# A change to a kernel

A Trainium2 kernel in raw Bass. Each change is traced through the code before it is run; then its result is given, and at the end why.

## The inputs

From the reference program:

~~~python
kernel_name = 'mk_flamingo_gated_d4_seqx_r8_9e8736'
~~~

The reference program's inputs, by name, type and shape:

~~~text
x: float32 [16, 64, 128]
ctx_1024: float32 [16, 64, 128]
itok_BxS_8_8191: int32 [16, 64]
itok_BxS2_1_8191: int32 [16, 64]
mask_BxSxS2_if1: int32 [16, 64, 64]
mask_BxS2_bk0: bool [16, 64]
g_xattn: float32 [4]
g_ffn: float32 [4]
L0_xattn_W: float32 [128, 256]
L0_xattn_b: float32 [128]
L0_ffn_Wq: float32 [128, 256]
L0_ffn_bq: float32 [256]
L0_ffn_bn_gamma: float32 [32]
L0_ffn_bn_beta: float32 [32]
L0_ffn_sub_key0: float32 [32, 16]
L0_ffn_sub_key1: float32 [32, 16]
L0_ffn_expert_down: float32 [128, 128]
L0_ffn_expert_up: float32 [128, 128]
L1_xattn_W_q: float32 [128, 128]
L1_xattn_W_k: float32 [128, 128]
L1_xattn_W_v: float32 [128, 128]
L1_xattn_W_o: float32 [128, 128]
L1_ffn_rW1: float32 [64, 128]
L1_ffn_rb1: float32 [64]
L1_ffn_ln_g: float32 [64]
L1_ffn_ln_b: float32 [64]
L1_ffn_rW2: float32 [8, 64]
L1_ffn_rb2: float32 [8]
L1_ffn_qW: float32 [8, 128, 128]
L1_ffn_qb: float32 [8, 128]
L1_ffn_kW: float32 [8, 128, 128]
L1_ffn_kb: float32 [8, 128]
L1_ffn_vW: float32 [8, 128, 128]
L1_ffn_vb: float32 [8, 128]
L1_ffn_oW: float32 [8, 128, 128]
L1_ffn_ob: float32 [8, 128]
L2_xattn_Wq: float32 [128, 128]
L2_xattn_Wk: float32 [128, 128]
L2_xattn_Wv: float32 [128, 128]
L2_xattn_Wo: float32 [128, 128]
L2_ffn_gate_w: float32 [16, 128]
L2_ffn_w1: float32 [16, 64, 128]
L2_ffn_w3: float32 [16, 64, 128]
L2_ffn_w2: float32 [16, 128, 64]
L2_ffn_sw1: float32 [64, 128]
L2_ffn_sw3: float32 [64, 128]
L2_ffn_sw2: float32 [128, 64]
L3_xattn_ln_x_g: float32 [128]
L3_xattn_ln_x_b: float32 [128]
L3_xattn_ln_l_g: float32 [128]
L3_xattn_ln_l_b: float32 [128]
L3_xattn_q_gamma: float32 [64]
L3_xattn_k_gamma: float32 [64]
L3_xattn_W_q: float32 [128, 128]
L3_xattn_W_kv: float32 [128, 256]
L3_xattn_W_out: float32 [128, 128]
L3_xattn_b_out: float32 [128]
L3_ffn_fast_b: float32 [16, 16]
L3_ffn_w_fc: float32 [512, 128]
L3_ffn_w_proj: float32 [128, 512]
L3_ffn_u: float32 [512, 16]
L3_ffn_v: float32 [16, 128]
L3_ffn_gate: float32 []
~~~

## The kernel

This version passes the check below. Parts that the changes do not touch are left out, as marked.

~~~python
from contextlib import ExitStack
import numpy as np
import concourse.bass as bass
from concourse import mybir
F32 = mybir.dt.float32
I32 = mybir.dt.int32
BF16 = mybir.dt.bfloat16
ACT = mybir.ActivationFunctionType
ALU = mybir.AluOpType
AX = mybir.AxisListType
P = 128
BATCH, SEQ, DIM = 16, 64, 128
TOKENS = BATCH * SEQ
TILES = TOKENS // P
HEADS, HEAD_DIM = 16, 8
HALF = 512
PK_HEADS, PK_KEYS, PK_TOP = 8, 32, 4
PK_EXPERTS = 128
PK_GROUPS = 2 * PK_HEADS
PK_FAR = PK_EXPERTS // PK_KEYS
# ... lines 21 to 26 left out
CHUNKS = HIDDEN // P
EPS = 1e-5
MASKED = -1e30
# ... lines 30 to 33 left out
POOL_HEADS = 12
# ... lines 35 to 58 left out
def build(nc, d_x, d_ctx, d_ctxt, d_pack, d_gates, d_qpos, d_kpos, d_mask, d_keep, d_out):
    ctx = ExitStack()
    with ctx:
        def sb(name, cols, dt=F32):
            return ctx.enter_context(nc.sbuf_tensor(name, [P, cols], dt))
        def sem(name):
            return ctx.enter_context(nc.semaphore(name))
        bank = [ctx.enter_context(nc.psum_tensor(f"bank{i}", [P, HALF], F32)) for i in range(8)]
        pack = sb("pack", PACK_COLS)
        def W(name, a=0, n=None, rows=P):
            at, width = OFFSET[name]
            return pack[0:rows, at + a:at + a + (width if n is None else n)]
        X = sb("X", TOKENS)
        H = sb("H", TOKENS)
        HT = sb("HT", TOKENS)
        CT = sb("ctxT", TOKENS)
        KBD = sb("KBD", RING_K * 2 * HEADS * SEQ)
        SCR = sb("scratch", 16384)
        VM = sb("VM", RING_V * 2 * PAIRS_H * V_COLS)
        QT = sb("QT", RING_Q * P)
        KT = sb("KT", RING_Q * P)
        PB = sb("probs", 2 * HEADS * SEQ)
        PTB = sb("probsT", 2 * HEADS * SEQ)
        OTB = sb("heads_outT", 2 * P)
        gates_in = sb("gates_in", 8)
        gate = sb("gate", 8)
# ... lines 85 to 90 left out
        qposf = sb("qposf", TILES)
        kpos = PB[:, 0:TILES * SEQ].bitcast(I32)
        mask = PB[:, TILES * SEQ:2 * TILES * SEQ].bitcast(I32)
        ND = QT[:, 0:TILES * SEQ]
        MADD = QT[:, TILES * SEQ:2 * TILES * SEQ]
        small = sb("small", 512)
# ... lines 97 to 101 left out
        Xt = X[:, :].rearrange("p (t d) -> p t d", t=TILES)
# ... lines 103 to 108 left out
        ident = W("ident")
# ... lines 110 to 116 left out
        own_vector = sem("own_vector")
        gate_ready = sem("gate_ready")
# ... lines 119 to 126 left out
        class Order:
            def __init__(self, eng, own):
                self.eng, self.sem, self.n = eng, own, 0
            def mark(self, ins):
                ins.then_inc(self.sem, 1)
                self.n += 1
            def settle(self):
                self.eng.wait_ge(self.sem, self.n)
            def link(self, ins):
                self.mark(ins)
                self.settle()
# ... lines 138 to 141 left out
        def norm_vector(v, order, src, dst, n, meanwhile=None):
# ... lines 143 to 151 left out
            for j in range(2):
                v.wait_ge(std_ready, 2 * n + j + 1)
                order.link(v.reciprocal(rstd[:, 4 * j:4 * j + 4], rstd[:, 4 * j:4 * j + 4]))
                for t in range(4 * j, 4 * j + 4):
                    v.tensor_scalar(dst(t), src(t), MV[:, t, 0:1], rstd[:, t:t + 1], ALU.subtract, ALU.mult)\
# ... lines 157 to 162 left out
        def turn_tensor(pe, src, norm_n, banks=(0, 1)):
            for t in range(TILES):
                pe.wait_ge(normed, TILES * norm_n + t + 1)
                ins = pe.transpose(bank[banks[t // 4]][:, P * (t % 4):P * (t % 4) + P], src(t), ident)
                if t % 4 == 3:
                    ins.then_inc(turned, 1)
        def turn_scalar(a, n, banks=(0, 1)):
            for j in range(2):
                a.wait_ge(turned, 2 * n + j + 1)
                a.copy(HT[:, HALF * j:HALF * j + HALF], bank[banks[j]][:, :]).then_inc(ht_ready, 1)
        def x_tile(t):
            return Xt[:, t, :]
        def h_tile(t):
            return Ht[:, t, :]
        def ht(t, n=1):
            return HT[:, P * t:P * (t + n)]
        def add_to_x(v, k, half, src):
            xs = X[:, HALF * half:HALF * half + HALF]
            return v.scalar_tensor_tensor(xs, src, gate[:, k:k + 1], xs, ALU.mult, ALU.add)
        CS = small[:, 0:BATCH]
        CSB = SCR[:, 0:TOKENS]
        def l0x_vector(v, o):
            v.wait_ge(in_x, 16)
            norm_vector(v, o, x_tile, h_tile, 0, meanwhile=lambda: context_mean_vector(v, o))
            v.wait_ge(gate_ready, 1)
            for j in range(2):
                v.wait_ge(l0_out, j + 1)
                add_to_x(v, 0, j, bank[2 + j][:, :])
        def context_mean_vector(v, o):
            v.wait_ge(in_ctx, 16)
            o.link(v.tensor_reduce(CS, CT[:, :].rearrange("p (b s) -> p b s", b=BATCH), AX.X, ALU.add))
            v.tensor_scalar(CSB.rearrange("p (b s) -> p b s", b=BATCH),
                            CS[:, :, None].to_broadcast([P, BATCH, SEQ]), 1.0 / SEQ, None, ALU.mult)\
                .then_inc(ctx_mean, 1)
        def four_rows(pe, k, name, width=P, n=4):
            row = W("rows", row_at[name], width, rows=1)[:, None, :].to_broadcast([1, n, width])
# ... lines 199 to 207 left out
                pe.matmul(bank[2 + t // 4][:, P * (t % 4):P * (t % 4) + P], CSB[:, P * t:P * t + P], W("w2t"),
                          start=False, stop=False)
            for t in range(TILES):
                pe.wait_ge(ht_ready, t // 4 + 1)
                ins = pe.matmul(bank[2 + t // 4][:, P * (t % 4):P * (t % 4) + P], ht(t), W("w1t"),
                                start=False, stop=(t % 4 == 3))
                if t % 4 == 3:
                    ins.then_inc(l0_out, 1)
# ... lines 216 to 238 stand in the diff
        pk_q, pk_qa = sem("pk_q"), sem("pk_qa")
# ... lines 240 to 258 stand in the diff
        def l0f_spread_keys_vector(v, o):
            v.wait_ge(pk_keyr, 1)
            o.link(v.reciprocal(knorm, knorm))
            shape = [P, 4, 2 * PK_KEYS]
            v.tensor_tensor(keybd.rearrange("p (h k) -> p h k", h=4), W("pk_keys").rearrange("p (h k) -> p h k", h=4),
                            knorm[:, None, :].to_broadcast(shape), ALU.mult).then_inc(pk_keys, 1)
        def l0f_vector(v, o):
            norm_vector(v, o, x_tile, h_tile, 1, meanwhile=lambda: l0f_ahead_vector(v, o))
# ... lines 267 to 269 left out
            for a_ in range(2):
                for j in range(2):
                    v.wait_ge(pk_qa, 2 * a_ + j + 1)
                    o.mark(v.bn_stats(st[:, 2 * a_ + j, :], qa[:, a_, HALF * j:HALF * j + HALF]))
            o.settle()
            for a_ in range(2):
                o.mark(v.bn_aggr(agg[:, a_, :], st[:, 2 * a_:2 * a_ + 2, :].rearrange("p a c -> p (a c)")))
            o.settle()
            msq = pkst[:, 28:30]
            o.link(v.tensor_tensor(msq, agg[:, :, 0], agg[:, :, 0], ALU.mult))
            v.tensor_tensor(agg[:, :, 1], agg[:, :, 1], msq, ALU.add).then_inc(pk_rowstat, 1)
            v.wait_ge(pk_stat, 1)
# ... lines 282 to 285 left out
            o.link(v.tensor_tensor(qvar, stat[:, 1:2], mean2, ALU.subtract))
            v.tensor_scalar(pkst[:, 34:35], qvar, EPS, None, ALU.add).then_inc(pk_qvar, 1)
            v.wait_ge(pk_qrstd, 1)
            scale, shift = pkst[:, 36:37], pkst[:, 37:38]
            o.link(v.reciprocal(pkst[:, 35:36], pkst[:, 35:36]))
            o.link(v.tensor_tensor(scale, pkst[:, 35:36], W("pk_gamma"), ALU.mult))
            o.link(v.tensor_tensor(pkst[:, 38:39], stat[:, 0:1], scale, ALU.mult))
            o.link(v.tensor_tensor(shift, W("pk_beta"), pkst[:, 38:39], ALU.subtract))
            for a_ in range(2):
                v.tensor_scalar(qn[:, a_, :], qa[:, a_, :], scale, shift, ALU.mult, ALU.add).then_inc(pk_qn, 1)
            l0f_spread_keys_vector(v, o)
            v.wait_ge(pk_norm2, 1)
# ... lines 298 to 349 stand in the diff
            for a_ in range(2):
                for j in range(2):
# ... lines 352 to 357 stand in the diff
            for a_ in range(2):
                ins = pe.matmul(bank[2][:, 0:2], W("pk_mean"), agg[:, a_, :], start=(a_ == 0), stop=(a_ == 1))
            ins.then_inc(pk_stat, 1)
            for a_ in range(2):
                pe.wait_ge(pk_sq, a_ + 1)
            for j in range(2):
                for a_ in range(2):
                    at = 64 * j + 32 * a_
                    ins = pe.matmul(bank[3][at:at + 32, :], W("pk_group"), sq[:, a_, HALF * j:HALF * j + HALF],
                                    start=True, stop=True)
            ins.then_inc(pk_norm2, 1)
            pe.wait_ge(pk_qvar, 1)
            pe.wait_ge(pk_n2, 1)
            for c in range(4):
                ins = pe.transpose(bank[2][:, P * c:P * c + P], n2[:, P * c:P * c + P], ident)
# ... lines 373 to 403 stand in the diff
            for a_ in range(2):
                for j in range(2):
# ... lines 406 to 447 stand in the diff
        a_t, a_r = sem("a_t"), sem("a_r")
        a_norm = [sem("a_norm_pool"), sem("a_norm_vector")]
# ... lines 450 to 456 stand in the diff
            def __init__(self, first, gate_k, wq, wk, wv, wo, rope=False, biased=False, keys=None):
                self.first, self.n, self.gate_k = first, TILES, gate_k
                self.wq, self.wk, self.wv, self.wo = wq, wk, wv, wo
                self.rope, self.biased, self.keys = rope, biased, keys
        spread_keys = SCR[:, 0:8192].rearrange("p (u b h k) -> p u b h k", u=RING_K, b=2, h=HEADS)
        cross1 = Attention(0, 2, "a1_q", "a1_k", "a1_v", "a1_o", biased=True, keys=spread_keys)
        cross2 = Attention(TILES, 4, None, None, "a2_v", "a2_o", rope=True, keys=KBDu)
        bias1 = KBD[:, :].rearrange("p (t h k) -> p t h k", t=TILES, h=HEADS)
        S_BANK, PT_BANK, O_BANK, PJ_BANK, Y_BANK = (0, 1), (2, 3), 4, (5, 6), 7
        def attend_tensor(pe, A):
            for s in range(A.n + lead_out + 1):
                i = s - lead_t
                if 0 <= i < A.n:
                    g = A.first + i
                    for half in range(2):
# ... lines 472 to 474 left out
                        for j in range(4):
                            at = 1024 * (g % 2) + HALF * half + P * j
                            ins = pe.transpose(bank[PT_BANK[half]][:, P * j:P * j + P], PB[:, at:at + P], ident)
                        ins.then_inc(a_t, 1)
                i = s - lead_s
                if 0 <= i < A.n:
                    g = A.first + i
# ... lines 482 to 488 left out
                    for half in range(2):
                        if g > 0:
                            pe.wait_ge(a_sub, 2 * (g - 1) + half + 1)
                        if A.biased:
                            pe.matmul(bank[S_BANK[half]][:, :], ident,
                                      bias1[:, i, 8 * half:8 * half + 8, :].rearrange("p h k -> p (h k)"),
# ... lines 495 to 502 left out
                if 0 <= i < A.n:
                    g = A.first + i
# ... lines 505 to 509 left out
                    for b in range(2):
                        for j in (0, 2, 4, 6, 1, 3, 5, 7):
                            at = 1024 * (g % 2) + P * j + SEQ * b
                            ins = pe.matmul(bank[O_BANK][V_COLS * (j // 2):V_COLS * (j // 2 + 1), SEQ * b:SEQ * b + SEQ],
                                            VMu[:, g % RING_V, b, j, :], PTB[:, at:at + SEQ],
# ... lines 515 to 517 left out
                if i < A.n:
                    g, t = A.first + i, i
# ... lines 520 to 540 left out
        def attend_scalar(a, A):
            for s in range(A.n + lead_pv + 1):
                i = s - 1
                if 0 <= i < A.n:
# ... lines 545 to 547 left out
                    if not A.rope:
# ... lines 549 to 552 left out
                        a.mul(QT[:, q0:q0 + P], pj[:, P:2 * P], SCALE8).then_inc(a_q, 1)
# ... lines 554 to 573 left out
                if 0 <= i < A.n:
                    g = A.first + i
                    for half in range(2):
# ... lines 577 to 580 left out
                        a.copy(PTB[:, at:at + HALF], bank[PT_BANK[half]][:, :]).then_inc(a_pt[half], 1)
# ... lines 582 to 589 left out
                if 0 <= i < A.n:
                    g = A.first + i
                    for half in range(2):
                        a.wait_ge(a_sub, 2 * g + half + 1)
                        at = 1024 * (g % 2) + HALF * half
                        a.activation(PB[:, at:at + HALF], PB[:, at:at + HALF], ACT.Exp).then_inc(a_exp, 1)
        def attend_vector(v, o, A):
            for s in range(lead_s, A.n + lead_out + 2):
                i = s - lead_n
                if 0 <= i < A.n:
# ... lines 600 to 608 left out
                    for half in range(2):
                        v.wait_ge(a_sum, 2 * g + half + 1)
                        if A.biased:
                            o.link(v.tensor_scalar(sums[half], sums[half], 1.0, None, ALU.add))
                        v.reciprocal(sums[half], sums[half]).then_inc(a_inv, 1)
# ... lines 614 to 616 left out
                    v.scalar_tensor_tensor(probs[:, 8:16], probs[:, 8:16], gated,
                                           sums[1][:, :, None].to_broadcast([P, 8, SEQ]), ALU.mult, ALU.mult)\
                        .then_inc(a_norm[1], 1)
                i = s - lead_out - 1
                if 0 <= i < A.n:
                    g, t = A.first + i, i
                    v.wait_ge(a_out, g + 1)
                    v.scalar_tensor_tensor(Xt[:, t, :], bank[Y_BANK][:, 0:P], gate[:, A.gate_k:A.gate_k + 1],
                                           Xt[:, t, :], ALU.mult, ALU.add).then_inc(a_x, 1)
                i = s - lead_s
                if 0 <= i < A.n:
                    g = A.first + i
# ... lines 629 to 634 left out
                    for half, (probs, scores, m) in enumerate(parts):
                        v.wait_ge(a_s, 2 * g + half + 1)
                        v.tensor_reduce(m, scores, AX.X, ALU.max).then_inc(a_max, 1)
                    if g >= 2:
                        v.wait_ge(a_t, 2 * (g - 1))
                    for half, (probs, scores, m) in enumerate(parts):
                        v.wait_ge(a_max, 2 * g + half + 1)
                        v.tensor_tensor(probs, scores, m[:, :, None].to_broadcast([P, 8, SEQ]),
                                        ALU.subtract).then_inc(a_sub, 1)
        def attend_pool(gp, A):
            for s in range(A.n + lead_n):
                i = s - 1
                if 0 <= i < A.n:
                    g = A.first + i
# ... lines 649 to 655 left out
                    shape = [P, 2, POOL_HEADS, SEQ]
                    gp.tensor_tensor(A.keys[:, g % RING_K, :, 0:POOL_HEADS, :], keys[:, :, None, :].to_broadcast(shape),
                                     W("head_rows", 0, POOL_HEADS)[:, None, :, None].to_broadcast(shape), ALU.mult)\
                        .then_inc(a_kbd[0], 1)
                i = s - lead_n
                if 0 <= i < A.n:
                    g = A.first + i
# ... lines 663 to 665 left out
                    r = rsum[:, 8 * (g % 2):8 * (g % 2) + 8]
                    gp.tensor_tensor(probs, probs, r[:, :, None].to_broadcast([P, 8, SEQ]), ALU.mult)\
                        .then_inc(a_norm[0], 1)
        def l1x_vector(v, o):
            norm_vector(v, o, x_tile, h_tile, 2)
            attend_vector(v, o, cross1)
        def l1x_pool(g):
            attend_pool(g, cross1)
# ... lines 674 to 686 stand in the diff
        def pick(v, o, logits, n, top, sub_sem, exp_sem, out, buf):
            lt, et, mt = (x.rearrange("p (t e) -> p t e", t=TILES) for x in buf[0:3])
            m8t = buf[3].rearrange("p (t e) -> p t e", t=TILES)
            o.link(v.tensor_copy(lt, logits))
            for t in range(TILES):
                o.mark(v.max(m8t[:, t, :], lt[:, t, :]))
            o.settle()
            o.mark(v.tensor_tensor(mt, lt, m8t[:, :, top - 1:top].to_broadcast([P, TILES, n]), ALU.is_ge))
            v.tensor_tensor(et, lt, m8t[:, :, 0:1].to_broadcast([P, TILES, n]), ALU.subtract).then_inc(sub_sem, 1)
            v.wait_ge(exp_sem, 1)
            o.settle()
            o.link(v.tensor_tensor(mt, mt, et, ALU.mult))
            o.link(v.tensor_reduce(rsum[:, 0:TILES], mt, AX.X, ALU.add))
            o.link(v.reciprocal(rsum[:, TILES:2 * TILES], rsum[:, 0:TILES]))
            return v.tensor_tensor(out, mt, rsum[:, TILES:2 * TILES, None].to_broadcast([P, TILES, n]), ALU.mult)
# ... lines 702 to 709 left out
        vbd = SCR[:, 0:8192].rearrange("p (r b h c) -> p r b h c", r=2, b=4, h=PAIRS_H)
        qx = SCR[:, 8192:16384].rearrange("p (r h b c) -> p r h b c", r=2, h=PAIRS_H, b=4)
        pick_t = PB[:, :].rearrange("p (s t) -> p s t", s=2)
        ohx = PTB[:, :].rearrange("p (s t c) -> p s t c", s=2, t=TILES)
        pair_p = (KT[:, 0:HALF], KT[:, HALF:2 * HALF], P2[:, :])
        pair_pt = (PTB[:, 0:HALF], PTB[:, HALF:2 * HALF])
        pair_o = (PTB[:, 2 * HALF:3 * HALF], PTB[:, 3 * HALF:4 * HALF])
# ... lines 717 to 721 left out
        lt, top0, top1, first_at = small[:, 0:64], small[:, 64:72], small[:, 72:80], small[:, 80:88]
        gap, g_first, g_second = small[:, 88:96], small[:, 96:104], small[:, 104:112]
        eq, pri = small[:, 128:192], small[:, 192:256]
        oh = (small[:, 256:320], small[:, 320:384])
        go = (small[:, 384:448], small[:, 448:512])
        pair_w = (small[:, 0:64], small[:, 64:128])
# ... lines 728 to 731 left out
        QUARTER_PIECES = 2 * PAIRS_H + 4
# ... lines 733 to 736 left out
        def pieces_of(u, part):
            first = QUARTER_PIECES * (u // 8 + 1)
            if first >= len(pieces):
                return range(0)
            k = 2 * (u % 8) + part
            return range(first + QUARTER_PIECES * k // 16, first + QUARTER_PIECES * (k + 1) // 16)
# ... lines 743 to 793 left out
        def choose_vector(v, o):
# ... lines 795 to 797 left out
            for s_, top in enumerate((top0, top1)):
                o.link(v.tensor_reduce(top, by_expert(lt), AX.X, ALU.max))
                if s_ == 1:
                    v.tensor_tensor(gap, top1, top0, ALU.subtract).then_inc(r_sub, 1)
# ... lines 802 to 821 left out
            v.tensor_tensor(GATES[:, :], go[0], go[1], ALU.add).then_inc(r_gates, 1)
        def l1f_vector(v, o):
# ... lines 824 to 832 left out
            for s in range(UNITS + 4):
                u = s
                if u < UNITS:
                    m = rowmax[:, 8 * (u % 2):8 * (u % 2) + 8]
                    scores = bank[u % 2][:, :].rearrange("p (h k) -> p h k", h=8)
# ... lines 838 to 846 left out
                if s >= 7 and (s - 7) % 4 == 0:
                    t = (s - 7) // 4
                    v.wait_ge(m_y, t + 1)
                    v.scalar_tensor_tensor(Xt[:, t, :], bank[7][:, 2 * P:3 * P], gate[:, 3:4], Xt[:, t, :],
                                           ALU.mult, ALU.add).then_inc(m_x, 1)
# ... lines 852 to 989 left out
        def l1f_scalar(a):
# ... lines 991 to 999 left out
            for j in range(2):
                a.wait_ge(r_turned, j + 2)
                a.activation(r1t[:, HALF * j:HALF * j + HALF], bank[j][0:AE_HID, :], ACT.Relu,
                             bias=W("r_b", rows=AE_HID), scale=W("r_g", rows=AE_HID)).then_inc(r_relu, 1)
# ... lines 1004 to 1006 left out
            a.activation(gap, gap, ACT.Exp).then_inc(r_exp, 1)
# ... lines 1008 to 1016 left out
            for s in range(UNITS + 3):
# ... lines 1018 to 1024 left out
                if u < UNITS:
# ... lines 1026 to 1028 left out
                    a.activation(pair_p[u % 3], pair_p[u % 3], ACT.Exp).then_inc(m_exp, 1)
# ... lines 1030 to 1061 left out
        def l2x_vector(v, o):
            norm_vector(v, o, x_tile, h_tile, 5)
            for r in range(4):
# ... lines 1065 to 1069 left out
                shape = [P, 8, SEQ]
# ... lines 1071 to 1075 left out
                v.tensor_tensor(by_batch(t_sin[:, at:at + HALF]), by_batch(bank[3 + 2 * (r % 2)][:, :]),
                                W(f"sin{src}")[:, None, :].to_broadcast(shape), ALU.mult).then_inc(rp_b, 1)
# ... lines 1078 to 1099 left out
        def expert_rows_vector(v, o):
# ... lines 1101 to 1104 left out
            v.tensor_copy(pick_three.rearrange("p (r c) -> p r c", c=SEQ),
                          flg[:, 0:FE, None].to_broadcast([P, FE, SEQ])).then_inc(f_w, 1)
        def l2f_vector(v, o):
# ... lines 1108 to 1118 left out
            for r in range(2 * PAIRS):
# ... lines 1120 to 1124 left out
                g_ = dst if shared else gated[:, at:at + HALF]
                ins = v.tensor_tensor(g_, bank[2 + r % 2][:, :], silu[:, at:at + HALF], ALU.mult)
                ins.then_inc(f_gated, 1)
                if not shared:
                    v.wait_ge(f_gated, r + 1)
                    v.tensor_tensor(dst, bank[4 + r % 2][:, :], g_, ALU.mult).then_inc(f_act, 1)
# ... lines 1131 to 1173 left out
        def l2f_scalar(a):
# ... lines 1175 to 1177 left out
            a.activation(fle, fle, ACT.Exp).then_inc(f_exp, 1)
# ... lines 1179 to 1218 left out
        def latent_mask_vector(v, o):
# ... lines 1220 to 1222 left out
            v.tensor_scalar(mask3[:, :, 0:SEQ], keep.rearrange("p (t k) -> p t k", t=TILES), 0.0, MASKED,
                            ALU.is_equal, ALU.mult).then_inc(l_mask, 1)
            o.mark(v.memset(vv[:, :, :, L_DIM:L_DIM + 1], 1.0))
        def l3x_vector(v, o):
# ... lines 1227 to 1242 left out
            v.reciprocal(rr, rr).then_inc(l_inv, 1)
# ... lines 1244 to 1250 left out
            for r in range(4):
# ... lines 1252 to 1256 left out
                v.tensor_tensor(p3[:, h, 4 * part:4 * part + 4, :], s3, m[:, :, None].to_broadcast([P, 4, KEYS]),
                                ALU.subtract).then_inc(l_sub, 1)
            for t in range(TILES):
# ... lines 1260 to 1263 left out
                v.tensor_tensor(on3[:, P * t:P * t + P].rearrange("p (h d) -> p h d", h=L_HEADS), o3[:, :, 0:L_DIM],
                                r_[:, :, None].to_broadcast([P, L_HEADS, L_DIM]), ALU.mult).then_inc(l_on, 1)
# ... lines 1266 to 1268 left out
        def l3x_pool(g):
# ... lines 1270 to 1275 left out
            g.tensor_tensor(x, x, rr[:, 0:16, None].to_broadcast([P, 16, L_DIM]), ALU.mult).then_inc(l_qkn, 1)
# ... lines 1277 to 1351 left out
        def l3x_scalar(a):
# ... lines 1353 to 1355 left out
            for n in (1, 0):
                for j in range(2):
                    a.wait_ge(turned, 2 * (7 - n) + j + 1)
                    g_, b_ = (W("l_g"), W("l_b")) if n == 0 else (W("x_g"), W("x_b"))
                    dst = cat_t[:, 8 * j:8 * j + 8, SEQ * (1 - n):SEQ * (2 - n)]
                    a.activation(dst, bank[2 * n + j][:, :].rearrange("p (b s) -> p b s", b=8), ACT.Identity,
                                 bias=b_, scale=g_).then_inc(l_cat, 1)
# ... lines 1363 to 1375 left out
            a.activation(rr[:, 0:16], ssc[:, 0:16], ACT.Sqrt, scale=float(L_DIM)).then_inc(l_rn, 1)
# ... lines 1377 to 1388 left out
            for r in range(4):
# ... lines 1390 to 1392 left out
                a.activation(pp[:, at:at + HALF], pp[:, at:at + HALF], ACT.Exp).then_inc(l_exp, 1)
# ... lines 1394 to 1417 left out
        def l3f_weights_vector(v, o):
# ... lines 1419 to 1428 left out
            shape = [P, CHUNKS, P]
# ... lines 1430 to 1436 left out
        def l3f_vector(v, o):
# ... lines 1438 to 1444 left out
            for j in range(2):
                v.wait_ge(b_y, j + 1)
                add_to_x(v, 7, j, bank[6 + j][:, :]).then_inc(final_x, 1)
# ... lines 1448 to 1459 left out
        def l3f_tensor(pe):
            turn_tensor(pe, h_tile, 10)
            for r in range(2 * CHUNKS):
# ... lines 1463 to 1467 left out
                pe.matmul(out[:, :], weff[:, P * c:P * c + P], HT[:, HALF * half:HALF * half + HALF],
# ... lines 1469 to 1498 left out
        def _(sp):
# ... lines 1500 to 1502 left out
            sp.dma_start(Xt, d_x.rearrange("(t p) d -> p t d", p=P)).then_inc(in_x, 16)
# ... lines 1504 to 1508 left out
            sp.dma_start(kpos[:, :], d_kpos).then_inc(in_small, 16)
            sp.dma_start(mask[:, :], d_mask).then_inc(in_small, 16)
            for g in range(2, len(GROUPS)):
                load_pack(g)
            for k in range(8):
# ... lines 1514 to 1516 left out
                if k == 7:
                    for j in range(2):
                        sp.wait_ge(final_x, j + 1)
                        sp.dma_start(d_out.rearrange("(t p) d -> p t d", p=P)[:, 4 * j:4 * j + 4],
                                     Xt[:, 4 * j:4 * j + 4]).then_inc(out_stored, 16)
                for g in first_use.get(k + 1, ()):
                    sp.wait_ge(in_pack[g], 16)
                end_layer(sp, k)
            sp.wait_ge(out_stored, 32)
        @block.gpsimd
        def _(g):
# ... lines 1528 to 1533 stand in the diff
                    l1x_pool(g)
                elif k == 3:
                    l1f_pool(g)
                elif k == 4:
                    l2x_pool(g)
                elif k == 6:
                    l3x_pool(g)
                end_layer(g, k)
        @block.scalar
        def _(a):
            for k in range(8):
                if k == 0:
# ... lines 1546 to 1549 left out
                    a.activation(gate[:, :], gates_in[:, :], ACT.Tanh).then_inc(gate_ready, 1)
# ... lines 1551 to 1614 left out
def lay_out(i):
# ... lines 1616 to 1716 left out
    kpos = np.repeat(f["itok_BxS2_1_8191"][:, None, :], SEQ, axis=1)
# ... lines 1718 to 1726 left out
        "kpos": by_tile(kpos.astype(np.int32)),
        "mask": by_tile(f["mask_BxSxS2_if1"].astype(np.int32)),
# ... lines 1729 to 1742 left out
~~~

## The check

Each version is built for the chip and then run in the instruction-level simulator with its race detector on. The run must end, and the outputs must be finite and agree with the reference within bounds. A version can fail by a data race, a semaphore race, a deadlock, NaN or inf, wrong values, a read of memory that it has not written, or a refusal by the build. The simulator fills memory that was never written with NaN and refuses most reads of bytes that still belong to an earlier tile.

## Change 1, to the kernel above

~~~diff
--- before.py
+++ after.py
@@ -216,23 +216,29 @@
         qa = SCR[:, 0:2048].rearrange("p (a t) -> p a t", a=2)
         qn = SCR[:, 2048:4096].rearrange("p (a t) -> p a t", a=2)
         sq = SCR[:, 4096:6144].rearrange("p (a t) -> p a t", a=2)
-        sc = SCR[:, 6144:10240].rearrange("p (t g k) -> p t g k", t=TILES, g=PK_GROUPS)
-        mk = SCR[:, 10240:14336].rearrange("p (t g k) -> p t g k", t=TILES, g=PK_GROUPS)
-        pw = SCR[:, 14336:16384].rearrange("p (b h i k) -> p b h i k", b=2, h=PK_HEADS, i=PK_FAR)
-        gelu_t = SCR[:, 0:1024]
-        wg = SCR[:, 2048:3072]
-        wexp = SCR[:, 3072:4096].rearrange("p (t e) -> p t e", t=TILES)
+        gelu_t = SCR[:, 6144:7168]
+        wg = SCR[:, 7168:7168 + 2 * P].rearrange("p (b t) -> p b t", b=2)
+        ex1 = SCR[:, 7424:7936].rearrange("p (b h k) -> p b h k", b=2, h=PK_HEADS)
+        mk1 = SCR[:, 7936:8448].rearrange("p (b h k) -> p b h k", b=2, h=PK_HEADS)
+        second = SCR[:, 8448:8960].rearrange("p (b h k) -> p b h k", b=2, h=PK_HEADS)
+        pw = SCR[:, 8960:11008].rearrange("p (b h i k) -> p b h i k", b=2, h=PK_HEADS, i=PK_FAR)
+        far = PTB[:, 1600:1600 + TILES * PK_KEYS].rearrange("p (t k) -> p t k", t=TILES)
+        TOPS, NEARS = PK_GROUPS * PK_TOP, PK_HEADS * PK_FAR
+        sx = PTB[:, 1856:2048].rearrange("p (b n) -> p b n", b=2)
+        ex = PTB[:, 256:448].rearrange("p (b n) -> p b n", b=2)
         keybd = PTB[:, 576:576 + 2 * P]
         keysq = PTB[:, 832:832 + 2 * P]
         pkst = small[:, 0:64]
         n2 = PTB[:, 1088:1088 + HALF]
         rn = small[:, 192:320]
-        top8 = small[:, 320:448]
-        totals = small[:, 448:464]
-        rtot = small[:, 464:480]
-        rem = small[:, 480:488]
-        near = small[:, 488:496]
-        farw = small[:, 496:504]
+        top8 = (small[:, 320:448], small[:, 64:192])
+        rn_p = bank[3][:, 0:P]
+        mk0 = bank[3][:, 128:192].rearrange("p (b h i) -> p b h i", b=2, h=PK_HEADS)
+        totals, rtot1 = bank[3][:, 192:208], bank[3][:, 208:216]
+        rtot0, near, near_sum = small[:, 448:456], small[:, 456:464], small[:, 464:472]
+        near0 = bank[3][:, 224:256].rearrange("p (h i) -> p h i", h=PK_HEADS)
+        rem = bank[3][:, 256:264]
+        SCORE_BANK, UP_BANK = (4, 5, 6), (2, 7)
         p0n = PTB[:, 0:TILES * PK_HEADS * PK_FAR]
         p0nt = p0n[:, :].rearrange("p (t h i) -> p t h i", t=TILES, h=PK_HEADS)
         knorm = PTB[:, 512:512 + 2 * PK_KEYS]
@@ -240,19 +246,20 @@
         pk_keys, pk_keysum, pk_keyr = sem("pk_keys"), sem("pk_keysum"), sem("pk_keyr")
         pk_rowstat, pk_stat, pk_qvar, pk_qrstd = sem("pk_rowstat"), sem("pk_stat"), sem("pk_qvar"), sem("pk_qrstd")
         pk_qn, pk_sq, pk_score, pk_norm2 = sem("pk_qn"), sem("pk_sq"), sem("pk_score"), sem("pk_norm2")
-        pk_n2, pk_rn, pk_sc, pk_exp = sem("pk_n2"), sem("pk_rn"), sem("pk_sc"), sem("pk_exp")
-        pk_p0, pk_pw, pk_w, pk_wt, pk_wg = sem("pk_p0"), sem("pk_pw"), sem("pk_w"), sem("pk_wt"), sem("pk_wg")
+        pk_n2, pk_rn, pk_sx, pk_exp = sem("pk_n2"), sem("pk_rn"), sem("pk_sx"), sem("pk_exp")
+        pk_p0, pk_pw, pk_far, pk_wg = sem("pk_p0"), sem("pk_pw"), sem("pk_far"), sem("pk_wg")
         pk_eh, pk_gelu, pk_out, pk_pwread = sem("pk_eh"), sem("pk_gelu"), sem("pk_out"), sem("pk_pwread")
-        pk_n2t = sem("pk_n2t")
+        pk_n2t, pk_x, pk_second = sem("pk_n2t"), sem("pk_x"), sem("pk_second")
         pk_mask, pk_chosen = sem("pk_mask"), sem("pk_chosen")
         def l0f_ahead_vector(v, o):
             v.tensor_tensor(keysq, W("pk_keys"), W("pk_keys"), ALU.mult).then_inc(pk_keys, 1)
             v.wait_ge(in_small, 16 * 3)
             o.link(v.tensor_copy(qposf[:, :], qpos[:, :]))
-            for t in range(TILES):
-                o.mark(v.tensor_scalar(ND[:, SEQ * t:SEQ * t + SEQ], kpos[:, SEQ * t:SEQ * t + SEQ],
-                                       qposf[:, t:t + 1], None, ALU.subtract))
-            o.mark(v.tensor_scalar(MADD[:, :], mask, 0.0, MASKED, ALU.is_equal, ALU.mult))
+            o.link(v.tensor_scalar(MADD[:, :], mask, 0.0, MASKED, ALU.is_equal, ALU.mult))
+            for t in range(TILES):
+                here = slice(SEQ * t, SEQ * t + SEQ)
+                v.scalar_tensor_tensor(ND[:, here], kpos[:, here], qposf[:, t:t + 1], MADD[:, here],
+                                       ALU.subtract, ALU.add)
         def l0f_keys_vector(v, o):
             v.wait_ge(pk_keysum, 1)
             v.tensor_scalar(knorm, bank[2][:, 0:2 * PK_KEYS], 1e-24, None, ALU.max).then_inc(pk_keys, 1)
@@ -298,52 +305,75 @@
             v.tensor_scalar(n2, bank[3][:, :], 1e-24, None, ALU.max).then_inc(pk_n2, 1)
             v.wait_ge(pk_rn, 2)
             o.link(v.reciprocal(rn, rn))
-            rng = rn.rearrange("p (t g) -> p t g", t=TILES)
-            fourth = top8.rearrange("p (g k) -> p g k", g=PK_GROUPS)[:, :, PK_TOP - 1:PK_TOP]
-            for step in range(TILES + 2):
+            v.tensor_copy(rn_p, rn).then_inc(pk_rn, 1)
+            v.wait_ge(pk_rn, 3)
+            rng = rn_p.rearrange("p (t g) -> p t g", t=TILES)
+            for step in range(TILES + 4):
                 t = step
                 if t < TILES:
+                    raw = bank[SCORE_BANK[t % 3]][:, :].rearrange("p (g k) -> p g k", g=PK_GROUPS)
+                    raw0, raw1 = (raw.rearrange("p (h c) k -> p h c k", c=2)[:, :, c] for c in range(2))
+                    top = top8[t % 2].rearrange("p (g k) -> p g k", g=PK_GROUPS)
+                    fourth = top.rearrange("p (h c) k -> p h c k", c=2)[:, :, :, PK_TOP - 1:PK_TOP]
                     v.wait_ge(pk_score, t + 1)
-                    v.tensor_tensor(sc[:, t], bank[4 + t % 4][:, :].rearrange("p (g k) -> p g k", g=PK_GROUPS),
-                                    rng[:, t, :, None].to_broadcast([P, PK_GROUPS, PK_KEYS]), ALU.mult)\
-                        .then_inc(pk_sc, 1)
-                    v.wait_ge(pk_sc, t + 1)
                     for g_ in range(PK_GROUPS):
-                        o.mark(v.max(top8[:, 8 * g_:8 * g_ + 8], sc[:, t, g_, :]))
+                        o.mark(v.max(top[:, g_, :], raw[:, g_, :]))
+                    if t >= 2:
+                        v.wait_ge(pk_exp, t - 1)
                     o.settle()
-                    v.tensor_tensor(mk[:, t], sc[:, t], fourth.to_broadcast([P, PK_GROUPS, PK_KEYS]), ALU.is_ge)\
-                        .then_inc(pk_mask, 1)
+                    v.tensor_tensor(sx[:, t % 2, 0:TOPS].rearrange("p (g k) -> p g k", g=PK_GROUPS),
+                                    top[:, :, 0:PK_TOP], rng[:, t, :, None].to_broadcast([P, PK_GROUPS, PK_TOP]),
+                                    ALU.mult).then_inc(pk_sx, 1)
+                    v.tensor_tensor(sx[:, t % 2, TOPS:TOPS + NEARS].rearrange("p (h i) -> p h i", h=PK_HEADS),
+                                    raw0[:, :, 0:PK_FAR], rn[:, PK_GROUPS * t:PK_GROUPS * (t + 1)].rearrange("p (h c) -> p h c", c=2)[:, :, 0:1]
+                                    .to_broadcast([P, PK_HEADS, PK_FAR]), ALU.mult).then_inc(pk_sx, 1)
+                    o.mark(v.tensor_tensor(mk0[:, t % 2], raw0[:, :, 0:PK_FAR],
+                                           fourth[:, :, 0].to_broadcast([P, PK_HEADS, PK_FAR]), ALU.is_ge))
+                    if t >= 2:
+                        v.wait_ge(pk_second, t - 1)
+                    v.tensor_tensor(mk1[:, t % 2], raw1, fourth[:, :, 1].to_broadcast([P, PK_HEADS, PK_KEYS]),
+                                    ALU.is_ge).then_inc(pk_mask, 1)
                 t = step - 1
                 if 0 <= t < TILES:
-                    v.wait_ge(pk_chosen, t + 1)
-                    first = mk[:, t].rearrange("p (h c) k -> p h c k", c=2)[:, :, 0, :]
-                    o.mark(v.tensor_reduce(totals, mk[:, t], AX.X, ALU.add))
-                    o.mark(v.tensor_reduce(rem, first[:, :, PK_FAR:PK_KEYS], AX.X, ALU.add))
+                    v.wait_ge(pk_exp, t + 1)
+                    o.mark(v.tensor_tensor(near0, mk0[:, t % 2], ex[:, t % 2, TOPS:TOPS + NEARS]
+                                           .rearrange("p (h i) -> p h i", h=PK_HEADS), ALU.mult))
+                    o.mark(v.tensor_reduce(totals, ex[:, t % 2, 0:TOPS].rearrange("p (g k) -> p g k", g=PK_GROUPS),
+                                           AX.X, ALU.add))
                     o.settle()
-                    o.link(v.reciprocal(rtot, totals))
-                    rt = rtot.rearrange("p (h c) -> p h c", c=2)
-                    o.mark(v.tensor_tensor(near, rt[:, :, 0], rt[:, :, 1], ALU.mult))
-                    o.mark(v.tensor_tensor(rem, rem, rt[:, :, 0], ALU.mult))
+                    tot = totals.rearrange("p (h c) -> p h c", c=2)
+                    o.mark(v.reciprocal(rtot0, tot[:, :, 0]))
+                    o.mark(v.reciprocal(rtot1, tot[:, :, 1]))
+                    o.mark(v.tensor_reduce(near_sum, near0, AX.X, ALU.add))
                     o.settle()
-                    v.tensor_tensor(p0nt[:, t], first[:, :, 0:PK_FAR],
-                                    near[:, :, None].to_broadcast([P, PK_HEADS, PK_FAR]), ALU.mult).then_inc(pk_p0, 1)
-                    o.mark(v.tensor_reduce(farw[:, t:t + 1], rem, AX.X, ALU.add))
-                t = step - 2
+                    o.mark(v.tensor_tensor(near, rtot1, rtot0, ALU.mult))
+                    o.mark(v.tensor_tensor(rem, tot[:, :, 0], near_sum, ALU.subtract))
+                    o.settle()
+                    o.mark(v.tensor_tensor(rem, rem, rtot0, ALU.mult))
+                    v.tensor_tensor(p0nt[:, t], near0, near[:, :, None].to_broadcast([P, PK_HEADS, PK_FAR]),
+                                    ALU.mult).then_inc(pk_p0, 1)
+                    o.settle()
+                    v.tensor_reduce(far[:, t, PK_KEYS - 1:PK_KEYS], rem, AX.X, ALU.add).then_inc(pk_far, 1)
+                    v.wait_ge(pk_p0, t + 1)
+                    v.wait_ge(pk_far, t + 1)
+                t = step - 3
                 if 0 <= t < TILES:
-                    v.wait_ge(pk_pw, t + 1)
-                    v.tensor_reduce(wexp[:, t, :], pw[:, t % 2].rearrange("p h i k -> p (i k) h"), AX.X, ALU.add)\
-                        .then_inc(pk_pwread, 1)
                     v.wait_ge(pk_pwread, t + 1)
-                    last = wexp[:, t, PK_EXPERTS - 1:PK_EXPERTS]
-                    v.tensor_tensor(last, last, farw[:, t:t + 1], ALU.add).then_inc(pk_w, 1)
-            for j in range(2):
-                v.wait_ge(pk_wt, j + 1)
-                v.wait_ge(pk_gelu, j + 1)
-                v.tensor_tensor(wg[:, HALF * j:HALF * j + HALF], bank[j][:, :],
-                                gelu_t[:, HALF * j:HALF * j + HALF], ALU.mult).then_inc(pk_wg, 1)
-            for j in range(2):
-                v.wait_ge(pk_out, j + 1)
-                add_to_x(v, 1, j, bank[4 + j][:, :])
+                    if t == 0:
+                        v.wait_ge(pk_gelu, 2)
+                    if t >= 2:
+                        v.wait_ge(pk_out, t - 1)
+                    v.tensor_tensor(wg[:, t % 2], bank[t % 2][:, 0:P], gelu_t[:, P * t:P * t + P], ALU.mult)\
+                        .then_inc(pk_wg, 1)
+                t = step - 4
+                if 0 <= t < TILES:
+                    peer_to_x(v, t)
+        def peer_to_x(v, t):
+            if t == 0:
+                v.wait_ge(gate_ready, 1)
+            v.wait_ge(pk_out, t + 1)
+            v.scalar_tensor_tensor(Xt[:, t, :], bank[UP_BANK[t % 2]][:, 0:P], gate[:, 1:2], Xt[:, t, :],
+                                   ALU.mult, ALU.add).then_inc(pk_x, 1)
         def l0f_tensor(pe):
             pe.wait_ge(pk_keys, 1)
             pe.matmul(bank[2][:, 0:2 * P], W("ones"), keysq, start=True, stop=True).then_inc(pk_keysum, 1)
@@ -352,6 +382,9 @@
                     pe.wait_ge(ht_ready, 2 * 1 + j + 1)
                     pe.matmul(bank[4 + 2 * a_ + j][:, :], W("pk_wq", P * a_, P), HT[:, HALF * j:HALF * j + HALF],
                               start=True, stop=True).then_inc(pk_q, 1)
+            for j in range(2):
+                pe.matmul(bank[j][:, :], W("pk_down"), HT[:, HALF * j:HALF * j + HALF],
+                          start=True, stop=True).then_inc(pk_eh, 1)
             pe.wait_ge(pk_keys, 2)
             pe.wait_ge(pk_rowstat, 1)
             agg = pkst[:, 24:28].rearrange("p (a c) -> p a c", a=2)
@@ -373,31 +406,41 @@
             ins.then_inc(pk_n2t, 1)
             pe.wait_ge(pk_qa, 4)
             pe.wait_ge(pk_keys, 3)
-            for t in range(TILES):
-                if t >= 4:
-                    pe.wait_ge(pk_sc, t - 3)
+            def scores(t):
+                if t >= 3:
+                    pe.wait_ge(pk_mask, t - 2)
+                    pe.wait_ge(pk_chosen, t - 2)
                 for a_ in range(2):
-                    ins = pe.matmul(bank[4 + t % 4][:, 2 * P * a_:2 * P * a_ + 2 * P], qn[:, a_, P * t:P * t + P],
-                                    keybd, start=True, stop=True)
+                    ins = pe.matmul(bank[SCORE_BANK[t % 3]][:, 2 * P * a_:2 * P * a_ + 2 * P],
+                                    qn[:, a_, P * t:P * t + P], keybd, start=True, stop=True)
                 ins.then_inc(pk_score, 1)
-            pe.wait_ge(pk_stat, 1)
-            for j in range(2):
-                if j == 0:
-                    pe.wait_ge(pk_rn, 2)
-                pe.matmul(bank[2 + j][:, :], W("pk_down"), HT[:, HALF * j:HALF * j + HALF],
-                          start=True, stop=True).then_inc(pk_eh, 1)
-            for t in range(TILES):
-                pe.wait_ge(pk_w, t + 1)
-                ins = pe.transpose(bank[t // 4][:, P * (t % 4):P * (t % 4) + P], wexp[:, t, :], ident)
-                if t % 4 == 3:
-                    ins.then_inc(pk_wt, 1)
-            pe.wait_ge(pk_sc, TILES)
-            for t in range(TILES):
-                pe.wait_ge(pk_wg, t // 4 + 1)
-                ins = pe.matmul(bank[4 + t // 4][:, P * (t % 4):P * (t % 4) + P], wg[:, P * t:P * t + P], W("pk_up"),
-                                start=True, stop=True)
-                if t % 4 == 3:
-                    ins.then_inc(pk_out, 1)
+            def up(t):
+                pe.wait_ge(pk_wg, t + 1)
+                if t >= 2:
+                    pe.wait_ge(pk_x, t - 1)
+                pe.matmul(bank[UP_BANK[t % 2]][:, 0:P], wg[:, t % 2], W("pk_up"), start=True, stop=True)\
+                    .then_inc(pk_out, 1)
+            for t in range(3):
+                scores(t)
+            pe.wait_ge(pk_gelu, 2)
+            pe.wait_ge(pk_rn, 2)
+            for t in range(TILES):
+                if t + 3 < TILES:
+                    scores(t + 3)
+                if t >= 2:
+                    pe.wait_ge(pk_wg, t - 1)
+                out = bank[t % 2][:, 0:P]
+                pe.wait_ge(pk_pw, t + 1)
+                for h in range(PK_HEADS):
+                    if h == PK_HEADS - 1:
+                        pe.wait_ge(pk_far, t + 1)
+                        pe.matmul(out[P - PK_KEYS:P, :], far[:, t, :], ident, start=False, stop=False)
+                    ins = pe.matmul(out, pw[:, t % 2, h].rearrange("p i k -> p (i k)"), ident,
+                                    start=(h == 0), stop=(h == PK_HEADS - 1))
+                ins.then_inc(pk_pwread, 1)
+                if t >= 1:
+                    up(t - 1)
+            up(TILES - 1)
         def l0f_scalar(a):
             a.wait_ge(pk_keys, 2)
             a.activation(knorm, knorm, ACT.Sqrt).then_inc(pk_keyr, 1)
@@ -406,42 +449,52 @@
                     a.wait_ge(pk_q, 2 * a_ + j + 1)
                     a.activation(qa[:, a_, HALF * j:HALF * j + HALF], bank[4 + 2 * a_ + j][:, :], ACT.Identity,
                                  bias=W("pk_bq", a_, 1)).then_inc(pk_qa, 1)
-            position_bias_scalar(a, range(0, 5))
+            for j in range(2):
+                a.wait_ge(pk_eh, j + 1)
+                a.activation(gelu_t[:, HALF * j:HALF * j + HALF], bank[j][:, :], ACT.Gelu).then_inc(pk_gelu, 1)
             a.wait_ge(pk_qvar, 1)
             a.activation(pkst[:, 35:36], pkst[:, 34:35], ACT.Sqrt).then_inc(pk_qrstd, 1)
             for a_ in range(2):
                 a.wait_ge(pk_qn, a_ + 1)
                 a.activation(sq[:, a_, :], qn[:, a_, :], ACT.Square).then_inc(pk_sq, 1)
-            position_bias_scalar(a, range(5, 13))
             a.wait_ge(pk_n2t, 1)
             for j in range(2):
                 src = bank[2][:, :].rearrange("p (c j a g) -> p j c a g", c=4, j=2, a=2)[:, j, :, :, 0:8]
                 a.activation(rn[:, 64 * j:64 * j + 64].rearrange("p (c a g) -> p c a g", c=4, a=2), src, ACT.Sqrt)\
                     .then_inc(pk_rn, 1)
-            position_bias_scalar(a, range(13, HEADS))
-            for t in range(TILES):
-                a.wait_ge(pk_mask, t + 1)
-                a.activation(sc[:, t], sc[:, t], ACT.Exp).then_inc(pk_exp, 1)
-            for j in range(2):
-                a.wait_ge(pk_eh, j + 1)
-                a.activation(gelu_t[:, HALF * j:HALF * j + HALF], bank[2 + j][:, :], ACT.Gelu).then_inc(pk_gelu, 1)
+            a.wait_ge(pk_rn, 3)
+            for t in range(TILES):
+                raw = bank[SCORE_BANK[t % 3]][:, :].rearrange("p (h c k) -> p h c k", h=PK_HEADS, c=2)
+                a.wait_ge(pk_score, t + 1)
+                if t >= 2:
+                    a.wait_ge(pk_second, t - 1)
+                for h in range(PK_HEADS):
+                    at = PK_GROUPS * t + 2 * h + 1
+                    ins = a.activation(ex1[:, t % 2, h, :], raw[:, h, 1, :], ACT.Exp, scale=rn[:, at:at + 1])
+                ins.then_inc(pk_chosen, 1)
+                a.wait_ge(pk_sx, 2 * t + 2)
+                if t >= 2:
+                    a.wait_ge(pk_far, t - 1)
+                a.activation(ex[:, t % 2], sx[:, t % 2], ACT.Exp).then_inc(pk_exp, 1)
+                position_bias_scalar(a, range(2 * t, 2 * t + 2))
         def l0f_pool(g):
-            g.wait_ge(a_sloped, 1)
             for step in range(TILES + 1):
                 t = step
                 if t < TILES:
-                    g.wait_ge(pk_exp, t + 1)
-                    g.tensor_tensor(mk[:, t], mk[:, t], sc[:, t], ALU.mult).then_inc(pk_chosen, 1)
+                    g.wait_ge(pk_mask, t + 1)
+                    g.wait_ge(pk_chosen, t + 1)
+                    if t >= 2:
+                        g.wait_ge(pk_pw, t - 1)
+                    g.tensor_tensor(second[:, t % 2], mk1[:, t % 2], ex1[:, t % 2], ALU.mult).then_inc(pk_second, 1)
                 t = step - 1
                 if 0 <= t < TILES:
                     g.wait_ge(pk_p0, t + 1)
+                    g.wait_ge(pk_second, t + 1)
                     if t >= 2:
                         g.wait_ge(pk_pwread, t - 1)
-                    second = mk[:, t].rearrange("p (h c) k -> p h c k", c=2)[:, :, 1, :]
                     shape = [P, PK_HEADS, PK_FAR, PK_KEYS]
                     g.tensor_tensor(pw[:, t % 2], p0nt[:, t][:, :, :, None].to_broadcast(shape),
-                                    second[:, :, None, :].to_broadcast(shape), ALU.mult).then_inc(pk_pw, 1)
-                    position_mask_pool(g, t)
+                                    second[:, t % 2][:, :, None, :].to_broadcast(shape), ALU.mult).then_inc(pk_pw, 1)
         a_proj, a_q, a_k, a_v = sem("a_proj"), sem("a_q"), sem("a_k"), sem("a_v")
         a_kbd = [sem("a_kbd_pool"), sem("a_kbd_scalar")]
         a_s, a_sub, a_exp = sem("a_s"), sem("a_sub"), sem("a_exp")
@@ -450,7 +503,6 @@
         a_sum, a_inv, a_max = sem("a_sum"), sem("a_inv"), sem("a_max")
         a_pt = [sem("a_pt0"), sem("a_pt1")]
         a_pv, a_ots, a_out, a_x = sem("a_pv"), sem("a_ots"), sem("a_out"), sem("a_x")
-        a_sloped = sem("a_sloped")
         rope_q, rope_k = sem("rope_q"), sem("rope_k")
         lead_s, lead_n, lead_t, lead_pv, lead_out = 2, 3, 4, 5, 6
         class Attention:
@@ -674,13 +726,8 @@
         bias_heads = bias1.rearrange("p t h k -> p h t k")
         def position_bias_scalar(a, heads):
             for h in heads:
-                ins = a.mul(bias_heads[:, h], ND.rearrange("p (t k) -> p t k", t=TILES),
+                a.mul(bias_heads[:, h], ND.rearrange("p (t k) -> p t k", t=TILES),
                             float(np.float32((2.0 ** (-8.0 / HEADS)) ** (h + 1))))
-            if HEADS - 1 in heads:
-                ins.then_inc(a_sloped, 1)
-        def position_mask_pool(g, t):
-            g.tensor_tensor(bias1[:, t], bias1[:, t],
-                            MADD[:, SEQ * t:SEQ * t + SEQ][:, None, :].to_broadcast([P, HEADS, SEQ]), ALU.add)
         r_h, r_turned, r_relu, r_logits, r_sub, r_exp = (sem("r_h"), sem("r_turned"), sem("r_relu"), sem("r_logits"),
                                                          sem("r_sub"), sem("r_exp"))
         r_gates, r_gt, r_ready = sem("r_gates"), sem("r_gt"), sem("r_ready")
@@ -1528,6 +1575,7 @@
             for k in range(8):
                 if k == 0:
                     g.memset(VM[:, :], 0.0)
+                    g.memset(far.rearrange("p t k -> p (t k)"), 0.0)
                 elif k == 1:
                     l0f_pool(g)
                 elif k == 2:
~~~

### Trace

1. Hunks in order.
- Views: `sc`, `mk`, `wexp` go. `gelu_t`, `wg`, `ex1`, `mk1`, `second`, `pw` get new SCR columns; `far`, `sx`, `ex` sit in PTB; `top8` becomes a pair; `rn_p`, `mk0`, `totals`, `rtot1`, `near0`, `rem` sit in bank 3.
- Semaphores: `pk_sx`, `pk_far`, `pk_x`, `pk_second` replace `pk_sc`, `pk_w`, `pk_wt`, `a_sloped`.
- `l0f_ahead_vector`: MADD first, then ND = kpos - qpos + MADD.
- `l0f_vector`: a pipeline of 12 steps with `peer_to_x`.
- `l0f_tensor`: `pk_down` to banks 0 and 1, scores in banks 4 to 6, head sum by matmul, `up` in banks 2 and 7.
- `l0f_scalar` and `l0f_pool`: new exps, early gelu, product `second`, `pw`.
- Bias helpers: slope only. Pool at k == 0: memset of `far`.

2. Space. In SCR, qa, qn and sq end at 6144; gelu_t ends at 7168, wg 7424, ex1 7936 (2·8·32 = 512), mk1 8448, second 8960, pw 11008 (2·8·4·32 = 2048). In PTB: p0n 0-256, ex 256-448, knorm 512-576, keybd to 832, keysq to 1088, n2 to 1600, far to 1856, sx to 2048. TOPS + NEARS = 64 + 32 = 96, twice 192, as sliced. In small: pkst 0-64, top8[1] 64-192, rn 192-320, top8[0] 320-448, then 448-472. Bank 3: 0-128, 128-192, 192-208, 208-216, 224-256, 256-264. Nothing overlaps.

3. Operand rules. Does any vector instruction take two PSUM tensors? The Trainium skill's PSUM page says the second would read as zeros. `sx` top part: top in SBUF, rng in PSUM. Near part: raw0 in PSUM with `rn`, not `rn_p`. `mk0` and `mk1`: raw with SBUF `fourth`. `near0`: mk0 with ex. `near`: rtot1 with SBUF rtot0. `rem`: tot with SBUF near_sum, then rem with rtot0. `p0nt`: near0 with SBUF near. One PSUM input each. Pool operands mk1, ex1, second, p0nt and pw are all SBUF. PSUM outputs are fp32.

4. ND and bias. MADD is linked before ND reads it. The eight ND writes carry no increment. Who orders them before `position_bias_scalar`? Scalar passes `a.wait_ge(pk_rn, 3)`, posted by a much later vector instruction on a strict FIFO queue, with vector settles between, so ND is complete. Masked entries become slope·(-1e30), at least about 4e27 in size even at slope 2^-8, which still swamps a score. Unmasked entries are slope·(kpos - qpos) as before. Two heads in each of eight trips make 16. The last multiply has no increment and meets `end_layer`, whose body is left out; the removed pool mask add also ended that way.

5. Early `pk_down`. Banks 0 and 1 held the transposes; the q loop waits `ht_ready` up to 4, so both were copied out. Gelu waits `pk_eh`, and PE waits `pk_gelu` 2 before the first head sum. Bank 2 is free for `up(0)` after `pk_rn` 2; bank 7 after `pk_qa` 4. `pk_rn` gets two scalar increments and a third from vector only after it saw 2, so PE's wait for 2 is unambiguous.

6. Score banks. scores(0..2) use 4, 5, 6. scores(3) reuses bank 4 after `pk_mask` 1 and `pk_chosen` 1: mk1(0) is vector's last read, the eighth Exp is scalar's. scores(7) on bank 5 waits for 5 and 5, tile 4. Closed for writes.

7. Do vector and scalar meet in a score bank? Both pass `pk_score` t + 1; scalar runs Exp over `raw[:, h, 1, :]` while vector runs `v.max` over the same bank, with nothing between them. Both only read, so no value depends on order and no conventional data race exists. The Trainium skill's PSUM page does count reads by two engines in one bank and quadrant as a collision on silicon. Whether this simulator's detector reports read against read is not shown. This stays open as the main risk.

8. Double buffers. sx(2) waits `pk_exp` 1; mk1(2) waits `pk_second` 1; ex1(2) waits `pk_second` 1; ex(2) waits `pk_far` 1, after vector read ex(0); second(2) waits `pk_pw` 1; pw(2) waits `pk_pwread` 1; wg(2) waits `pk_out` 1; up(2) waits `pk_x` 1; head sum 2 into bank 0 waits `pk_wg` 1. Scalar's exp waits `pk_sx` 2t + 2, both writes. top8[0] at tile 2 follows the step 1 wait on `pk_far`, later than the tile 0 readers. mk0(t) is marked and settled in the next step before near0 reads it, or by the near0 step's predecessors; for the last tile this needs a check.

9. That check: at step 8 the tile 8 part is skipped, so no settle precedes near0(7). mk0(7) was marked at step 7, after that step's max settle. Later in step 7 the tile 6 part runs `o.settle()` with the counter including mk0(7). Closed. At step 1, tile 1's settle covers mk0(0).

10. Bank 3 chains. near0 and totals settle before reciprocals and near_sum; those settle before near and rem; those before `rem * rtot0` and p0nt; a settle precedes the far reduce. `pk_p0` and `pk_far` are then awaited.

11. Deadlock. Vector step 3 needs score(3): PE trip 0 issues it after mask(0), chosen(0). It then needs pwread(0): pw(0) needs p0(0) from step 1. Step 4 `peer_to_x(0)` needs up(0), at the end of PE trip 1, with pw(1) from step 2 and wg(0) from step 3. Middle, step 7: wg(4) needs pwread(4) in trip 4, with wg(2) from step 5, and out(2) from trip 3. Last: step 10 makes wg(7), final `up(7)` needs `pk_x` 6 from step 9, step 11 consumes it. Pool issues second(t+1) before pw(t), which needs mask(t+1), issued before the wait for pw(t). No cycle.

12. Values. Each head matmul by ident adds the transpose of pw, so eight give the head sum by (i, k), the old wexp order. far is zero but column 31, landing on row 127 of `out[96:128]`, the old last expert; start partition 96 is legal, and h = 0 opened the group over all rows. Memset of far by pool in k == 0 precedes the read across `end_layer`; other uses of PTB in layer 0 are not printed. Raw comparison with the raw fourth value preserves choice because rn is positive. rem = (total - near)/total equals the old far sum apart from rounding.

13. Weighing. Counts, buffers and operands close. The riskiest new access is scalar's Exp beside vector's reads of the same score bank; writes to that bank are closed by `pe.wait_ge(pk_mask, t - 2)` and `pe.wait_ge(pk_chosen, t - 2)`, while the read pair is ordered by nothing and could be reported as a bank conflict. Since no write takes part, the forecast is a pass, with that conflict as the alternative.

Verdict before the run: it passes the check (chance of passing: 69 in 100).

### Result

The version failed with a data race.

~~~text
PsumBankConflict: PSUM bank conflict (core 0): Activation READ(bank4) and the earlier DVE READ(bank4) both use PSUM bank 4, partitions 0-31, and nothing orders them: the earlier instruction is DVE instruction #92 and engine Activation is only synchronized with DVE instructions through #91.
Prior Instruction I-4356 : DVE Max wait:S[pk_score]>=1 out=[dt.float32@small_set+320:[[512, 128], [1, 8]]] in=[dt.float32@bank4_set:[[512, 128], [1, 32]]]  update:S[own_vector]++1
Current Instruction I-318 : ACT Activation wait:S[pk_score]>=1 out=[dt.float32@scratch_set+7424:[[16384, 128], [1, 32]]] in=[dt.float32@bank4_set+32:[[512, 128], [1, 32]], 0, dt.float32@small_set+193:[[512, 128], [1, 1]], 0] func=ActivationFunctionType.Exp 
~~~

## Trying a fix

Step 7 found it: DVE #92, the first `v.max` of tile 0, and Activation I-318, the `ex1` Exp, share bank 4 after `pk_score` 1; Activation knows DVE only through #91. The Exp must follow `mk1`, vector's last bank read, so it must await `pk_mask`.

~~~diff
--- before.py
+++ after.py
@@ -467,4 +467,5 @@
                 raw = bank[SCORE_BANK[t % 3]][:, :].rearrange("p (h c k) -> p h c k", h=PK_HEADS, c=2)
                 a.wait_ge(pk_score, t + 1)
+                a.wait_ge(pk_mask, t + 1)
                 if t >= 2:
                     a.wait_ge(pk_second, t - 1)
~~~

`pk_mask` t + 1 follows every vector read of the tile's score bank, and PE refills it only after `pk_chosen`, so both directions are ordered. No cycle appears: vector's mask for tile t needs exp and second only of tile t - 2, and the wait for exp of tile t comes in step t + 1. No space or count changes. The remaining risk is a hidden second fault, perhaps around PTB or a left-out line; a pass is likely. Chance of passing: 84 in 100.

The patched version passed the check.

The pass confirms that ordering the raw Exps after `mk1` removes the reported conflict and that no second fault stops this check; the patched version was not run on a chip. This is a cure. It gives up the overlap of those Exps with vector's reads of the same bank. The Exp of `sx` reads only SBUF, yet it stays behind them and so waits for `mk1` too. The kept `pk_score` wait is now implied by the `pk_mask` wait.

## Why change 1 failed

The deciding rule, from the Trainium skill's PSUM page, is that two engines may not use one PSUM bank and quadrant at the same time, even when both only read. Before the change vector alone read the score banks: it copied the scaled scores into `sc` in SBUF, and scalar's Exp ran there.

A chip would be exposed too: that page reports `PSUM_COLLISION` for ScalarE and VectorE reads, at disjoint columns too.

The trace in hindsight. Step 7 found the pair and then misjudged it. It says "Both only read, so no value depends on order and no conventional data race exists", and step 13 built the pass on "Since no write takes part".

The PSUM page, which step 7 itself cited, says colliding readers mostly get wrong data, so a value does depend on the timing. Step 7 rightly left open whether the detector reports two reads, but step 13 then forecast a pass with no support for an exemption.

Step 6 correctly took `mk1` as vector's last read of the bank, but used `pk_mask` only to protect PE's refill. The patched version gives scalar that same wait.

To carry over. When a change makes ScalarE and VectorE consume the same PSUM bank after one producer semaphore, look for a wait that orders the two consumers. Reads of disjoint columns still collide within a bank and quadrant when they overlap in time.
